# Interaction-kernel staging moved to DMA, with new split schedule and buffer depths

A Trainium2 kernel in raw Bass, reviewed for correctness before it was run.

## The reference

~~~python
import numpy as np
import jax
import jax.numpy as jnp
def _softmax(x, axis=-1):
    return jax.nn.softmax(x, axis=axis)
def _gelu(x):
    return jax.nn.gelu(x, approximate=True)
def _silu(x):
    return jax.nn.silu(x)
def _sigmoid(x):
    return jax.nn.sigmoid(x)
def _layernorm(x, axis=-1, eps=1e-05):
    m = jnp.mean(x, axis=axis, keepdims=True)
    v = jnp.var(x, axis=axis, keepdims=True)
    return (x - m) / jnp.sqrt(v + eps)
def _scatter_add(tgt, idx, src, axis=0):
    return tgt.at[idx].add(src)
def _segment_sum(src, seg, n):
    return jax.ops.segment_sum(src, seg, n)
kernel_name = 'mk_dlrm_tower_d1_rec_r8_09b791'
def setup_inputs(seed: int=0):
    np.random.seed(seed)
    _w = jnp.asarray
    def _rec_inputs():
        import jax
        import jax.numpy as jnp
        _tk = jax.random.key(seed)
        dense_ctx = jax.random.normal(jax.random.fold_in(_tk, 190), (512, 16), jnp.float32)
        ids = jnp.stack([jax.random.randint(jax.random.fold_in(_tk, 200 + f), (512,), 0, v, jnp.int32) for f, v in enumerate([1250, 1000, 125000, 1000, 1000, 12500, 1250, 1000, 12500, 1250, 1250, 1250, 12500, 1000, 12500, 125000, 12500, 125000, 1250, 1000, 1250, 1000, 1000, 1000, 1000, 12500, 1250, 1000, 1000, 12500, 1250, 12500])], axis=1)
        tbl_0 = 0.05 * jax.random.normal(jax.random.fold_in(_tk, 500 + 0), (1250, 64), jnp.float32)
        tbl_1 = 0.05 * jax.random.normal(jax.random.fold_in(_tk, 500 + 1), (1000, 64), jnp.float32)
        tbl_2 = 0.05 * jax.random.normal(jax.random.fold_in(_tk, 500 + 2), (125000, 64), jnp.float32)
        tbl_3 = 0.05 * jax.random.normal(jax.random.fold_in(_tk, 500 + 3), (1000, 64), jnp.float32)
        tbl_4 = 0.05 * jax.random.normal(jax.random.fold_in(_tk, 500 + 4), (1000, 64), jnp.float32)
        tbl_5 = 0.05 * jax.random.normal(jax.random.fold_in(_tk, 500 + 5), (12500, 64), jnp.float32)
        tbl_6 = 0.05 * jax.random.normal(jax.random.fold_in(_tk, 500 + 6), (1250, 64), jnp.float32)
        tbl_7 = 0.05 * jax.random.normal(jax.random.fold_in(_tk, 500 + 7), (1000, 64), jnp.float32)
        tbl_8 = 0.05 * jax.random.normal(jax.random.fold_in(_tk, 500 + 8), (12500, 64), jnp.float32)
        tbl_9 = 0.05 * jax.random.normal(jax.random.fold_in(_tk, 500 + 9), (1250, 64), jnp.float32)
        tbl_10 = 0.05 * jax.random.normal(jax.random.fold_in(_tk, 500 + 10), (1250, 64), jnp.float32)
        tbl_11 = 0.05 * jax.random.normal(jax.random.fold_in(_tk, 500 + 11), (1250, 64), jnp.float32)
        tbl_12 = 0.05 * jax.random.normal(jax.random.fold_in(_tk, 500 + 12), (12500, 64), jnp.float32)
        tbl_13 = 0.05 * jax.random.normal(jax.random.fold_in(_tk, 500 + 13), (1000, 64), jnp.float32)
        tbl_14 = 0.05 * jax.random.normal(jax.random.fold_in(_tk, 500 + 14), (12500, 64), jnp.float32)
        tbl_15 = 0.05 * jax.random.normal(jax.random.fold_in(_tk, 500 + 15), (125000, 64), jnp.float32)
        tbl_16 = 0.05 * jax.random.normal(jax.random.fold_in(_tk, 500 + 16), (12500, 64), jnp.float32)
        tbl_17 = 0.05 * jax.random.normal(jax.random.fold_in(_tk, 500 + 17), (125000, 64), jnp.float32)
        tbl_18 = 0.05 * jax.random.normal(jax.random.fold_in(_tk, 500 + 18), (1250, 64), jnp.float32)
        tbl_19 = 0.05 * jax.random.normal(jax.random.fold_in(_tk, 500 + 19), (1000, 64), jnp.float32)
        tbl_20 = 0.05 * jax.random.normal(jax.random.fold_in(_tk, 500 + 20), (1250, 64), jnp.float32)
        tbl_21 = 0.05 * jax.random.normal(jax.random.fold_in(_tk, 500 + 21), (1000, 64), jnp.float32)
        tbl_22 = 0.05 * jax.random.normal(jax.random.fold_in(_tk, 500 + 22), (1000, 64), jnp.float32)
        tbl_23 = 0.05 * jax.random.normal(jax.random.fold_in(_tk, 500 + 23), (1000, 64), jnp.float32)
        tbl_24 = 0.05 * jax.random.normal(jax.random.fold_in(_tk, 500 + 24), (1000, 64), jnp.float32)
        tbl_25 = 0.05 * jax.random.normal(jax.random.fold_in(_tk, 500 + 25), (12500, 64), jnp.float32)
        tbl_26 = 0.05 * jax.random.normal(jax.random.fold_in(_tk, 500 + 26), (1250, 64), jnp.float32)
        tbl_27 = 0.05 * jax.random.normal(jax.random.fold_in(_tk, 500 + 27), (1000, 64), jnp.float32)
        tbl_28 = 0.05 * jax.random.normal(jax.random.fold_in(_tk, 500 + 28), (1000, 64), jnp.float32)
        tbl_29 = 0.05 * jax.random.normal(jax.random.fold_in(_tk, 500 + 29), (12500, 64), jnp.float32)
        tbl_30 = 0.05 * jax.random.normal(jax.random.fold_in(_tk, 500 + 30), (1250, 64), jnp.float32)
        tbl_31 = 0.05 * jax.random.normal(jax.random.fold_in(_tk, 500 + 31), (12500, 64), jnp.float32)
        _rk = jax.random.fold_in(_tk, 7)
        W_top1 = 0.0441942 * jax.random.normal(jax.random.fold_in(_tk, 801), (512, 512), jnp.float32)
        W_top2 = 0.0441942 * jax.random.normal(jax.random.fold_in(_tk, 802), (512, 256), jnp.float32)
        W_top3 = 0.0625 * jax.random.normal(jax.random.fold_in(_tk, 803), (256, 1), jnp.float32)
        b_top1 = jnp.zeros((512,), jnp.float32)
        b_top2 = jnp.zeros((256,), jnp.float32)
        return (dense_ctx, ids, tbl_0, tbl_1, tbl_2, tbl_3, tbl_4, tbl_5, tbl_6, tbl_7, tbl_8, tbl_9, tbl_10, tbl_11, tbl_12, tbl_13, tbl_14, tbl_15, tbl_16, tbl_17, tbl_18, tbl_19, tbl_20, tbl_21, tbl_22, tbl_23, tbl_24, tbl_25, tbl_26, tbl_27, tbl_28, tbl_29, tbl_30, tbl_31, W_top1, b_top1, W_top2, b_top2, W_top3)
    dense_ctx, ids, tbl_0, tbl_1, tbl_2, tbl_3, tbl_4, tbl_5, tbl_6, tbl_7, tbl_8, tbl_9, tbl_10, tbl_11, tbl_12, tbl_13, tbl_14, tbl_15, tbl_16, tbl_17, tbl_18, tbl_19, tbl_20, tbl_21, tbl_22, tbl_23, tbl_24, tbl_25, tbl_26, tbl_27, tbl_28, tbl_29, tbl_30, tbl_31, W_top1, b_top1, W_top2, b_top2, W_top3 = _rec_inputs()
    def _L0_rec_setup():
        import jax, jax.numpy as jnp
        import numpy as np
        BATCH = 256
        NUM_FIELDS = 32
        EMBED = 64
        NPAIRS = NUM_FIELDS * (NUM_FIELDS - 1) // 2
        ROW, COL = np.triu_indices(NUM_FIELDS, k=1)
        ROW = jnp.asarray(ROW)
        COL = jnp.asarray(COL)
        key = jax.random.key(seed)
        k1, k2 = jax.random.split(key)
        emb_inputs = jax.random.normal(k1, (BATCH, NUM_FIELDS, EMBED), dtype=jnp.float32)
        fan_in = NPAIRS * EMBED
        fan_out = EMBED * EMBED
        std = float(np.sqrt(2.0 / (fan_in + fan_out)))
        kernel = jax.random.normal(k2, (EMBED, NPAIRS, EMBED), dtype=jnp.float32) * std
        return {'emb_inputs': emb_inputs, 'kernel': kernel}
    _L0_rec_all = _L0_rec_setup()
    _L0_rec_in = {k: v for k, v in _L0_rec_all.items() if k in ('kernel',)}
    del _L0_rec_all
    return {'dense_ctx': dense_ctx, 'ids': ids, 'tbl_0': tbl_0, 'tbl_1': tbl_1, 'tbl_2': tbl_2, 'tbl_3': tbl_3, 'tbl_4': tbl_4, 'tbl_5': tbl_5, 'tbl_6': tbl_6, 'tbl_7': tbl_7, 'tbl_8': tbl_8, 'tbl_9': tbl_9, 'tbl_10': tbl_10, 'tbl_11': tbl_11, 'tbl_12': tbl_12, 'tbl_13': tbl_13, 'tbl_14': tbl_14, 'tbl_15': tbl_15, 'tbl_16': tbl_16, 'tbl_17': tbl_17, 'tbl_18': tbl_18, 'tbl_19': tbl_19, 'tbl_20': tbl_20, 'tbl_21': tbl_21, 'tbl_22': tbl_22, 'tbl_23': tbl_23, 'tbl_24': tbl_24, 'tbl_25': tbl_25, 'tbl_26': tbl_26, 'tbl_27': tbl_27, 'tbl_28': tbl_28, 'tbl_29': tbl_29, 'tbl_30': tbl_30, 'tbl_31': tbl_31, 'W_top1': W_top1, 'b_top1': b_top1, 'W_top2': W_top2, 'b_top2': b_top2, 'W_top3': W_top3, 'L0_rec_kernel': _L0_rec_in['kernel']}
def reference(dense_ctx, ids, tbl_0, tbl_1, tbl_2, tbl_3, tbl_4, tbl_5, tbl_6, tbl_7, tbl_8, tbl_9, tbl_10, tbl_11, tbl_12, tbl_13, tbl_14, tbl_15, tbl_16, tbl_17, tbl_18, tbl_19, tbl_20, tbl_21, tbl_22, tbl_23, tbl_24, tbl_25, tbl_26, tbl_27, tbl_28, tbl_29, tbl_30, tbl_31, W_top1, b_top1, W_top2, b_top2, W_top3, L0_rec_kernel):
    import jax
    import jax.numpy as jnp
    def _L0_rec_ref(emb_inputs, kernel):
        import jax, jax.numpy as jnp
        import numpy as np
        BATCH = 256
        NUM_FIELDS = 32
        EMBED = 64
        NPAIRS = NUM_FIELDS * (NUM_FIELDS - 1) // 2
        ROW, COL = np.triu_indices(NUM_FIELDS, k=1)
        ROW = jnp.asarray(ROW)
        COL = jnp.asarray(COL)
        p = emb_inputs[:, ROW]
        q = emb_inputs[:, COL]
        kp = jnp.einsum('bpj,ipj->bpi', p, kernel)
        outputs = jnp.sum(kp * q, axis=-1)
        return outputs[:, None, :]
    e = jnp.stack([tbl_0[ids[:, 0]], tbl_1[ids[:, 1]], tbl_2[ids[:, 2]], tbl_3[ids[:, 3]], tbl_4[ids[:, 4]], tbl_5[ids[:, 5]], tbl_6[ids[:, 6]], tbl_7[ids[:, 7]], tbl_8[ids[:, 8]], tbl_9[ids[:, 9]], tbl_10[ids[:, 10]], tbl_11[ids[:, 11]], tbl_12[ids[:, 12]], tbl_13[ids[:, 13]], tbl_14[ids[:, 14]], tbl_15[ids[:, 15]], tbl_16[ids[:, 16]], tbl_17[ids[:, 17]], tbl_18[ids[:, 18]], tbl_19[ids[:, 19]], tbl_20[ids[:, 20]], tbl_21[ids[:, 21]], tbl_22[ids[:, 22]], tbl_23[ids[:, 23]], tbl_24[ids[:, 24]], tbl_25[ids[:, 25]], tbl_26[ids[:, 26]], tbl_27[ids[:, 27]], tbl_28[ids[:, 28]], tbl_29[ids[:, 29]], tbl_30[ids[:, 30]], tbl_31[ids[:, 31]]], axis=1)
    z = _L0_rec_ref(e, L0_rec_kernel)
    z = z.reshape(z.shape[0], -1)
    h = jnp.concatenate([z, dense_ctx], axis=1)
    h = jnp.maximum(h @ W_top1 + b_top1, 0.0)
    h = jnp.maximum(h @ W_top2 + b_top2, 0.0)
    y = h @ W_top3
    return y
_drawn_inputs = setup_inputs
def setup_inputs(seed=0):
    import zlib
    import numpy as np
    out = dict(_drawn_inputs(seed))
    spreads = {'b_top1': (0.0, 0.1), 'b_top2': (0.0, 0.1)}
    factors = {'tbl_0': 8.0,
     'tbl_1': 8.0,
     'tbl_2': 8.0,
     'tbl_3': 8.0,
     'tbl_4': 8.0,
     'tbl_5': 8.0,
     'tbl_6': 8.0,
     'tbl_7': 8.0,
     'tbl_8': 8.0,
     'tbl_9': 8.0,
     'tbl_10': 8.0,
     'tbl_11': 8.0,
     'tbl_12': 8.0,
     'tbl_13': 8.0,
     'tbl_14': 8.0,
     'tbl_15': 8.0,
     'tbl_16': 8.0,
     'tbl_17': 8.0,
     'tbl_18': 8.0,
     'tbl_19': 8.0,
     'tbl_20': 8.0,
     'tbl_21': 8.0,
     'tbl_22': 8.0,
     'tbl_23': 8.0,
     'tbl_24': 8.0,
     'tbl_25': 8.0,
     'tbl_26': 8.0,
     'tbl_27': 8.0,
     'tbl_28': 8.0,
     'tbl_29': 8.0,
     'tbl_30': 8.0,
     'tbl_31': 8.0,
     'L0_rec_kernel': 8.0}
    for name, (base, spread) in spreads.items():
        noise = np.random.default_rng([zlib.crc32(name.encode()), seed]).standard_normal(out[name].shape)
        drawn = base * np.exp(spread * noise) if base else spread * noise
        out[name] = jnp.asarray(drawn.astype(out[name].dtype))
    for name, factor in factors.items():
        out[name] = (out[name] * factor).astype(out[name].dtype)
    return out
~~~

## The kernel before

This version passed the check below.

~~~python
from contextlib import ExitStack
import concourse.bass as bass
from concourse import mybir
F32 = mybir.dt.float32
F32R = mybir.dt.float32r
I32 = mybir.dt.int32
ALU = mybir.AluOpType
ACT = mybir.ActivationFunctionType
P = 128
FIELDS = 32
D = 64
B = 512
HB = B // 2
BT, HBT = B // P, HB // P
DENSE = 16
STAGES = FIELDS // 2
PAIRS = FIELDS * (FIELDS - 1) // 2
H1, H2 = 512, 256
KC1, KC2, NC1, NC2 = 4, H1 // P, H1 // P, H2 // P
CHUNK_PAIRS = STAGES
CHUNKS = PAIRS // CHUNK_PAIRS
BLOCKS_PER_CHUNK = CHUNK_PAIRS // 4
HALF_COLS = CHUNK_PAIRS // 2 * D
K_BUFS = 2
GATHER_BUFS = 4
PARTS_BUFS = 2
MOVING_BUFS = 3
PSUM_BUFS = 3
PROD_BUFS = 5
LAG = 2
AHEAD = 4
EARLY = 4
Z_TILES = 64
def pair_index(r, c):
    return r * (FIELDS - 1) - r * (r - 1) // 2 + c - r - 1
def pair_order():
    pairs = [pair_index(2 * l, 2 * l + 1) for l in range(STAGES)]
    for l in range(STAGES):
        for k in range(l):
            for c in (2 * l, 2 * l + 1):
                pairs += [pair_index(2 * k, c), pair_index(2 * k + 1, c)]
    return pairs
def visits():
    first = [(0, l) for l in range(STAGES)]
    second = [(1, l) for l in range(STAGES)]
    return first[:-2] + [second[0], first[-2], second[1], first[-1]] + second[2:]
def steps():
    order, starts = [], []
    for v, (_, l) in enumerate(visits()):
        starts.append(len(order))
        order += [("blocks", v, k, min(2, l - k)) for k in range(0, l, 2)] + [("diagonal", v)]
    places = []
    for v in range(len(starts)):
        earliest = starts[v - 1] if 0 < v < STAGES - 2 else starts[max(0, v - MOVING_BUFS + 1)]
        places.append(max(earliest, starts[v] - AHEAD))
    for v in reversed(range(len(starts))):
        order.insert(places[v], ("fields", v))
    return order
def tiles_of(step):
    if step[0] == "blocks":
        return [(k, f) for k in range(step[2], step[2] + step[3]) for f in (0, 1)]
    return [(None, 1)] if step[0] == "diagonal" else []
def z_row(t, h):
    return P * (t // Z_TILES) + 32 * (t % 4) + 16 * h + (t % Z_TILES) // 4
def z_layout():
    rows, spare, t = [0] * (PAIRS + DENSE), [], 0
    for l in range(STAGES):
        for k in range(l):
            for f in (0, 1):
                for h in (0, 1):
                    rows[z_row(t, h)] = pair_index(2 * k + h, 2 * l + f)
                t += 1
        rows[z_row(t, 0)] = pair_index(2 * l, 2 * l + 1)
        rows[z_row(t, 1)] = PAIRS + l
        spare.append((l, z_row(t, 1)))
        t += 1
    return rows, spare
def split_schedule(order):
    before = {0: [0, 1]}
    n = 2
    for v, count in enumerate([2, 2, 2, 2, 3, 3, 3, 3, 2, 2, 2, 2, 1]):
        before.setdefault(order.index(("diagonal", v)) + 1, []).extend(range(n, n + count))
        n += count
    assert n == CHUNKS
    return before
class Sum:
    def __init__(self, half, tiles, after):
        self.half, self.tiles, self.after = half, tiles, after
def sum_groups(order):
    groups = []
    for half in (0, 1):
        tiles = [(i, at) for i, s in enumerate(order) if visits()[s[1]][0] == half for at in range(len(tiles_of(s)))]
        now = []
        for t, (i, at) in enumerate(tiles):
            now.append((t, i, at))
            if len(now) == 4 or t + 1 == len(tiles) or tiles[t + 1][0] > now[0][1] + 3:
                groups.append(Sum(half, now, i + LAG))
                now = []
    return sorted(groups, key=lambda g: (g.after, g.half))
def build(nc, dense_t, ids, tables, k_chunks, w1, w2, b1_b2_w3, out):
    order, visit = steps(), visits()
    split_before = split_schedule(order)
    _, spare_rows = z_layout()
    products = [i for i, s in enumerate(order) if s[0] != "fields"]
    product_no = {i: n for n, i in enumerate(products)}
    visit_products = [1 + max(product_no[i] for i in products if order[i][1] == v) for v in range(len(visit))]
    visit_no = {hl: v for v, hl in enumerate(visit)}
    groups = sum_groups(order)
    last_group = {i: n for n, g in enumerate(groups) for _, i, _ in g.tiles}
    blocks = [(l, k) for l in range(STAGES) for k in range(l)]
    z_group = {KC1 * g.half + t // Z_TILES: n for n, g in enumerate(groups) for t, _, _ in g.tiles
               if t % Z_TILES == Z_TILES - 1}
    z_after = {groups[n].after: c for c, n in z_group.items()}
    with ExitStack() as ctx:
        def sb(name, shape, dt=F32):
            return ctx.enter_context(nc.sbuf_tensor(name, shape, dt))
        def sem(name):
            return ctx.enter_context(nc.semaphore(name))
        ids_sb = sb("ids_sb", [P, BT, FIELDS], I32)
        gathered = sb("gathered", [P, GATHER_BUFS, HBT, 2, D])
        k_raw = sb("k_raw", [P, K_BUFS, HALF_COLS])
        k_parts = sb("k_parts", [P, K_BUFS, 2, HALF_COLS], F32R)
        k_split = sb("k_split", [P, CHUNKS * CHUNK_PAIRS * D + D], F32R)
        e_pair = sb("e_pair", [P, STAGES + EARLY, HB])
        e_parts = sb("e_parts", [P, PARTS_BUFS, 2, HB], F32R)
        e_moving = sb("e_moving", [P, MOVING_BUFS, 2, 2, HB], F32R)
        prod = sb("prod", [P, PROD_BUFS, 4, HB])
        select = sb("select", [P, 16, 32])
        ident = sb("ident", [P, P])
        z_sb = sb("z_sb", [P, KC1, B])
        columns = sb("columns", [P, NC1 + 2 * NC2])
        b1_sb = columns[:, 0:NC1]
        b2_sb = columns[:, NC1:NC1 + NC2]
        w3_sb = columns[:, NC1 + NC2:]
        w1_sb = k_parts[:].bitcast(F32).rearrange("p a w c -> p (a w c)").rearrange("p (c n) -> p c n", c=KC1)
        w2_sb = k_raw[:].rearrange("p a c -> p (a c)").rearrange("p (c n) -> p c n", c=KC2)
        spare = e_pair[:].rearrange("p k b -> p (k b)").rearrange("p (c b) -> p c b", b=B)
        h1_sb = spare[:, 0:NC1, :]
        h2_sb = spare[:, NC1:NC1 + NC2, :]
        y_sb = spare[0:1, NC1 + NC2, :]
        slots = [ctx.enter_context(nc.psum_tensor(f"slot{i}", [P, 2 * B], F32)) for i in range(PSUM_BUFS)]
        z_ps = [ctx.enter_context(nc.psum_tensor(f"z_ps{i}", [P, B], F32)) for i in range(2)]
        ids_in = sem("ids_in")
        k_raw_in = [sem(f"k_raw_in{i}") for i in range(K_BUFS)]
        k_lo_in = [sem(f"k_lo_in{i}") for i in range(K_BUFS)]
        gather_in = [sem(f"gather_in{i}") for i in range(GATHER_BUFS)]
        weights_in = sem("weights_in")
        dense_in = [sem(f"dense_in{c}") for c in range(2 * KC1)]
        y_out = sem("y_out")
        zeros_made = sem("zeros_made")
        consts_made = sem("consts_made")
        select_made = sem("select_made")
        k_hi_made = sem("k_hi_made")
        k_hi_moved = sem("k_hi_moved")
        k_lo_made = sem("k_lo_made")
        fields_turned = sem("fields_turned")
        e_hi_made = sem("e_hi_made")
        e_pair_made = sem("e_pair_made")
        e_lo_made = sem("e_lo_made")
        e_moved = sem("e_moved")
        forms_made = sem("forms_made")
        products_made = sem("products_made")
        sums_made = sem("sums_made")
        z_copied = sem("z_copied")
        h1_summed = sem("h1_summed")
        h1_made = [sem(f"h1_made{i}") for i in range(2)]
        h2_summed = sem("h2_summed")
        h2_made = sem("h2_made")
        y_summed = sem("y_summed")
        y_copied = sem("y_copied")
        def k_place(n):
            return k_split[:, n * 2 * HALF_COLS:(n + 1) * 2 * HALF_COLS]
        def k_landed(eng, n):
            eng.wait_ge(k_lo_in[n % K_BUFS], 32 * (n // K_BUFS + 1))
        def pair_place(half, k):
            return STAGES + k if half and k < EARLY else k
        def free_slot(eng, i):
            if i < PSUM_BUFS:
                return
            old = order[i - PSUM_BUFS]
            if old[0] == "fields":
                eng.wait_ge(e_pair_made, old[1] + 1)
            else:
                eng.wait_ge(products_made, product_no[i - PSUM_BUFS] + 1)
        def h_ps(n):
            return slots[(len(order) + n // 2) % PSUM_BUFS][:, (n % 2) * B:(n % 2 + 1) * B]
        block = ctx.enter_context(nc.Block())
        @block.sync
        def _(sp):
            def move(to, of):
                return sp.dma_start(to.bitcast(F32), of.bitcast(F32))
            def load(n):
                if n >= K_BUFS:
                    sp.wait_ge(k_lo_made, n - K_BUFS + 1)
                    sp.wait_ge(k_hi_moved, n - K_BUFS + 1)
                sp.dma_start(k_raw[:, n % K_BUFS, :], k_chunks[n]).then_inc(k_raw_in[n % K_BUFS], 16)
            def bring_k(n):
                sp.wait_ge(k_lo_made, n + 1)
                for h in (0, 1):
                    move(k_place(n)[D:P, h * HALF_COLS:(h + 1) * HALF_COLS],
                         k_parts[h * D:(h + 1) * D, n % K_BUFS, 1, :]).then_inc(k_lo_in[n % K_BUFS], 16)
            def dense(c):
                half, kc = divmod(c, KC1)
                sp.wait_ge(z_copied, c + 1)
                for l, row in spare_rows:
                    if row // P == kc:
                        sp.dma_start(z_sb[row % P:row % P + 1, kc, half * HB:(half + 1) * HB],
                                     dense_t[l:l + 1, half * HB:(half + 1) * HB]).then_inc(dense_in[c], 16)
            sp.dma_start(ids_sb[:], ids.rearrange("(t p) f -> p t f", p=P)).then_inc(ids_in, 16)
            for n in range(K_BUFS):
                load(n)
            for i in range(len(order) + LAG):
                for n in split_before.get(i, []):
                    bring_k(n)
                    if n + K_BUFS < CHUNKS:
                        load(n + K_BUFS)
                if i < len(order) and order[i] == ("diagonal", visit_no[1, STAGES - 4]):
                    for n in range(CHUNKS - K_BUFS, CHUNKS):
                        k_landed(sp, n)
                    sp.wait_ge(k_hi_moved, CHUNKS)
                    sp.dma_start(w1_sb, w1.rearrange("(c p) n -> p c n", p=P)).then_inc(weights_in, 16)
                    sp.dma_start(w2_sb, w2.rearrange("(c p) n -> p c n", p=P)).then_inc(weights_in, 16)
                    sp.dma_start(columns[:], b1_b2_w3).then_inc(weights_in, 16)
                if i in z_after:
                    dense(z_after[i])
            sp.wait_ge(y_copied, 1)
            sp.dma_start(out.rearrange("b o -> o b"), y_sb).then_inc(y_out, 16)
            sp.wait_ge(y_out, 16)
        @block.gpsimd
        def _(pool):
            nc.gpsimd.memset(ident[:], 0.0).then_inc(zeros_made, 1)
            pool.wait_ge(zeros_made, 1)
            nc.gpsimd.affine_select(out=ident[:], in_=ident[:], compare_op=ALU.not_equal, fill=1.0, base=0,
                                    pattern=[[-1, P]], channel_multiplier=1).then_inc(consts_made, 1)
            pool.wait_ge(ids_in, 16)
            for v, (half, l) in enumerate(visit):
                if v >= GATHER_BUFS:
                    pool.wait_ge(fields_turned, v - GATHER_BUFS + 1)
                for f in (0, 1):
                    for t in range(HBT):
                        field = 2 * l + f
                        nc.gpsimd.indirect_dma_start(
                            gathered[:, v % GATHER_BUFS, t, f, :], None, tables[field],
                            bass.IndirectOffsetOnAxis(ap=ids_sb[:, half * HBT + t, field:field + 1], axis=0),
                        ).then_inc(gather_in[v % GATHER_BUFS], 16)
        @block.scalar
        def _(act):
            def k_hi(n):
                act.wait_ge(k_raw_in[n % K_BUFS], 16 * (n // K_BUFS + 1))
                if n >= K_BUFS:
                    k_landed(act, n - K_BUFS)
                nc.scalar.copy(k_parts[:, n % K_BUFS, 0, :], k_raw[:, n % K_BUFS, :]).then_inc(k_hi_made, 1)
                for h in (0, 1):
                    last = nc.scalar.copy(k_place(n)[0:D, h * HALF_COLS:(h + 1) * HALF_COLS],
                                          k_raw[h * D:(h + 1) * D, n % K_BUFS, :])
                last.then_inc(k_hi_moved, 1)
            def fields(i, v):
                half, l = visit[v]
                ps = slots[i % PSUM_BUFS][:, 0:HB]
                act.wait_ge(fields_turned, v + 1)
                nc.scalar.copy(e_parts[:, v % PARTS_BUFS, 0, :], ps).then_inc(e_hi_made, 1)
                if half and l >= EARLY:
                    act.wait_ge(products_made, visit_products[visit_no[0, STAGES - 1]])
                nc.scalar.copy(e_pair[:, pair_place(half, l), :], ps).then_inc(e_pair_made, 1)
                act.wait_ge(e_hi_made, v + 1)
                if v >= MOVING_BUFS:
                    act.wait_ge(forms_made, visit_products[v - MOVING_BUFS])
                for which in (0, 1):
                    if which == 1:
                        act.wait_ge(e_lo_made, v + 1)
                    for f in (0, 1):
                        for h in (0, 1):
                            nc.scalar.copy(e_moving[h * D:(h + 1) * D, v % MOVING_BUFS, f, which, :],
                                           e_parts[f * D:(f + 1) * D, v % PARTS_BUFS, which, :]).then_inc(e_moved, 1)
            for i in range(len(order) + LAG):
                for n in split_before.get(i, []):
                    k_hi(n)
                if i < len(order) and order[i][0] == "fields":
                    fields(i, order[i][1])
                if i in z_after:
                    c = z_after[i]
                    half, kc = divmod(c, KC1)
                    act.wait_ge(sums_made, z_group[c] + 1)
                    nc.scalar.copy(z_sb[:, kc, half * HB:(half + 1) * HB], z_ps[c % 2][:, 0:HB]).then_inc(z_copied, 1)
            act.wait_ge(weights_in, 3 * 16)
            for n in range(0, NC1, 2):
                act.wait_ge(h1_summed, n + 1)
                nc.scalar.activation(h1_sb[:, n, :], h_ps(n), ACT.Relu, bias=b1_sb[:, n:n + 1]).then_inc(h1_made[0], 1)
            act.wait_ge(h2_summed, 1)
            nc.scalar.activation(h2_sb[:, 0, :], h_ps(NC1), ACT.Relu, bias=b2_sb[:, 0:1]).then_inc(h2_made, 1)
            act.wait_ge(y_summed, 1)
            nc.scalar.copy(y_sb, z_ps[0][0:1, :]).then_inc(y_copied, 1)
        @block.vector
        def _(dve):
            nc.vector.memset(select[:], 0.0).then_inc(select_made, 1)
            flat = select[:].rearrange("p s m -> p (s m)")
            dve.wait_ge(select_made, 1)
            nc.vector.memset(flat[0:D, 0:16 * 32:33], 1.0).then_inc(select_made, 1)
            nc.vector.memset(flat[D:P, 16:16 * 32:33], 1.0).then_inc(select_made, 1)
            def k_lo(n):
                dve.wait_ge(k_hi_made, n + 1)
                nc.vector.tensor_tensor(k_parts[:, n % K_BUFS, 1, :], k_raw[:, n % K_BUFS, :],
                                        k_parts[:, n % K_BUFS, 0, :], ALU.subtract).then_inc(k_lo_made, 1)
            def fields_lo(v):
                dve.wait_ge(e_pair_made, v + 1)
                if v >= PARTS_BUFS:
                    dve.wait_ge(e_moved, 8 * (v - PARTS_BUFS + 1))
                nc.vector.tensor_tensor(e_parts[:, v % PARTS_BUFS, 1, :], e_pair[:, pair_place(*visit[v]), :],
                                        e_parts[:, v % PARTS_BUFS, 0, :], ALU.subtract).then_inc(e_lo_made, 1)
            def product(i):
                n, step = product_no[i], order[i]
                half, l = visit[step[1]]
                ps = slots[i % PSUM_BUFS][:].rearrange("p (t b) -> p t b", b=HB)
                to = prod[:, n % PROD_BUFS, :, :]
                dve.wait_ge(forms_made, n + 1)
                if n >= PROD_BUFS:
                    dve.wait_ge(sums_made, last_group[products[n - PROD_BUFS]] + 1)
                if step[0] == "blocks":
                    k, count = step[2:]
                    dve.wait_ge(e_pair_made, visit_no[half, k + count - 1] + 1)
                    at = pair_place(half, k)
                    nc.vector.tensor_tensor(
                        to[:, 0:2 * count, :].rearrange("p (k f) b -> p k f b", f=2),
                        ps[:, 0:2 * count, :].rearrange("p (k f) b -> p k f b", f=2),
                        e_pair[:, at:at + count, :].unsqueeze(2).broadcast_to([P, count, 2, HB]),
                        ALU.mult).then_inc(products_made, 1)
                else:
                    dve.wait_ge(e_pair_made, step[1] + 1)
                    nc.vector.tensor_tensor(to[0:D, 0, :], ps[0:D, 0, :], e_pair[0:D, pair_place(half, l), :],
                                            ALU.mult).then_inc(products_made, 1)
            waiting = None
            for i in range(len(order)):
                for n in split_before.get(i, []):
                    k_lo(n)
                if order[i][0] == "fields":
                    if waiting is not None:
                        fields_lo(waiting)
                    waiting = order[i][1]
                    if order[i + 1][1] == waiting:
                        fields_lo(waiting)
                        waiting = None
                else:
                    product(i)
                    if waiting is not None:
                        fields_lo(waiting)
                        waiting = None
            dve.wait_ge(weights_in, 3 * 16)
            for n in range(1, NC1, 2):
                dve.wait_ge(h1_summed, n + 1)
                nc.vector.tensor_scalar(h1_sb[:, n, :], h_ps(n), b1_sb[:, n:n + 1], 0.0, ALU.add,
                                        ALU.max).then_inc(h1_made[1], 1)
            dve.wait_ge(h2_summed, 2)
            nc.vector.tensor_scalar(h2_sb[:, 1, :], h_ps(NC1 + 1), b2_sb[:, 1:2], 0.0, ALU.add,
                                    ALU.max).then_inc(h2_made, 1)
        @block.tensor
        def _(pe):
            def turn(i, v):
                pe.wait_ge(gather_in[v % GATHER_BUFS], 2 * HBT * 16 * (v // GATHER_BUFS + 1))
                free_slot(pe, i)
                for t in range(HBT):
                    rows = gathered[:, v % GATHER_BUFS, t, :, :].rearrange("p f d -> p (f d)")
                    last = nc.tensor.transpose(slots[i % PSUM_BUFS][:, t * P:(t + 1) * P], rows, ident[:])
                last.then_inc(fields_turned, 1)
            def forms(i):
                step = order[i]
                v, (half, l) = step[1], visit[step[1]]
                free_slot(pe, i)
                pe.wait_ge(e_moved, 8 * (v + 1))
                for at, (k, f) in enumerate(tiles_of(step)):
                    pair = l if k is None else CHUNK_PAIRS + 4 * blocks.index((l, k)) + 2 * f
                    if half == 0 and f == 0 or k is None:
                        k_landed(pe, pair // CHUNK_PAIRS)
                        pe.wait_ge(k_hi_moved, (pair + 1) // CHUNK_PAIRS + 1)
                    ps = slots[i % PSUM_BUFS][:, at * HB:(at + 1) * HB]
                    weights = k_split[:, pair * D:(pair + 2) * D]
                    for which in (0, 1):
                        last = nc.tensor.matmul(ps, weights, e_moving[:, v % MOVING_BUFS, f, which, :],
                                                start=(which == 0), stop=(which == 1), skip_group_check=True)
                last.then_inc(forms_made, 1)
            def sums(n):
                group = groups[n]
                pe.wait_ge(products_made, product_no[group.tiles[-1][1]] + 1)
                for t, i, at in group.tiles:
                    c, u = KC1 * group.half + t // Z_TILES, t % Z_TILES
                    if c >= 2 and u == 0:
                        pe.wait_ge(z_copied, c - 1)
                    rows = P if order[i][0] == "blocks" else D
                    g = 32 * (t % 4)
                    last = nc.tensor.matmul(z_ps[c % 2][g:g + 32, 0:HB], select[0:rows, u // 4, :],
                                            prod[0:rows, product_no[i] % PROD_BUFS, at, :],
                                            start=(u < 4), stop=(u >= Z_TILES - 4), skip_group_check=True)
                last.then_inc(sums_made, 1)
            pe.wait_ge(consts_made, 1)
            pe.wait_ge(select_made, 3)
            for i in range(len(order) + LAG):
                if i < len(order):
                    if order[i][0] == "fields":
                        turn(i, order[i][1])
                    else:
                        forms(i)
                for n, group in enumerate(groups):
                    if group.after == i:
                        sums(n)
            pe.wait_ge(weights_in, 3 * 16)
            pe.wait_ge(products_made, len(products))
            for kcs in ((0, 1, 2), (3,)):
                pe.wait_ge(z_copied, KC1 + kcs[-1] + 1)
                for kc in kcs:
                    for c in (kc, KC1 + kc):
                        pe.wait_ge(dense_in[c], 16 * sum(row // P == kc for _, row in spare_rows))
                for n in range(NC1):
                    for kc in kcs:
                        last = nc.tensor.matmul(h_ps(n), w1_sb[:, kc, n * P:(n + 1) * P], z_sb[:, kc, :],
                                                start=(kc == 0), stop=(kc == KC1 - 1))
                    if kcs[-1] == KC1 - 1:
                        last.then_inc(h1_summed, 1)
            for kc in range(KC2):
                pe.wait_ge(h1_made[kc % 2], kc // 2 + 1)
                for m in range(NC2):
                    last = nc.tensor.matmul(h_ps(NC1 + m), w2_sb[:, kc, m * P:(m + 1) * P], h1_sb[:, kc, :],
                                            start=(kc == 0), stop=(kc == KC2 - 1))
                    if kc == KC2 - 1:
                        last.then_inc(h2_summed, 1)
            pe.wait_ge(h2_made, NC2)
            for m in range(NC2):
                last = nc.tensor.matmul(z_ps[0][0:1, :], w3_sb[:, m:m + 1], h2_sb[:, m, :],
                                        start=(m == 0), stop=(m == NC2 - 1))
            last.then_inc(y_summed, 1)
def kernel(**inputs):
    import numpy as np
    import concourse.bacc as bacc
    from concourse.bass_utils import run_bass_kernel_spmd
    arrays = {name: np.ascontiguousarray(a) for name, a in inputs.items()}
    laid = {f"tbl_{f}": arrays[f"tbl_{f}"] for f in range(FIELDS)}
    laid["ids"] = arrays["ids"]
    laid["dense_t"] = np.ascontiguousarray(arrays["dense_ctx"].T)
    k = arrays["L0_rec_kernel"][:, pair_order(), :].reshape(D, CHUNKS, 2, HALF_COLS)
    laid["k_chunks"] = np.ascontiguousarray(k.transpose(1, 2, 0, 3).reshape(CHUNKS, P, HALF_COLS))
    laid["w1"] = np.ascontiguousarray(arrays["W_top1"][z_layout()[0]])
    laid["w2"] = arrays["W_top2"]
    vectors = [arrays[n].reshape(-1, P) for n in ("b_top1", "b_top2", "W_top3")]
    laid["b1_b2_w3"] = np.ascontiguousarray(np.concatenate(vectors).T)
    nc = bacc.Bacc("TRN2", target_bir_lowering=False, num_devices=1)
    ap = {n: nc.dram_tensor(n, a.shape, mybir.dt.from_np(a.dtype), kind="ExternalInput").ap() for n, a in laid.items()}
    out = nc.dram_tensor("y", (B, 1), F32, kind="ExternalOutput").ap()
    build(nc, ap["dense_t"], ap["ids"], [ap[f"tbl_{f}"] for f in range(FIELDS)], ap["k_chunks"],
          ap["w1"], ap["w2"], ap["b1_b2_w3"], out)
    r = run_bass_kernel_spmd(nc, [laid], core_ids=[0])
    return r.results[0]["y"]
~~~

## The change

The change takes work off ScalarE. The rounded high half of each interaction-kernel chunk now travels from `k_parts` to `k_split` by DMA beside the low half, so one semaphore array, `k_in`, covers both. Chunk splits are spread over the product steps of the first fourteen visits instead of bunched after each diagonal. A third chunk buffer is paid for with fewer gather and product buffers, and fields are turned earlier (`AHEAD = 5`).

~~~diff
--- before.py
+++ after.py
@@ -20,16 +20,16 @@
 CHUNK_PAIRS = STAGES
 CHUNKS = PAIRS // CHUNK_PAIRS
 BLOCKS_PER_CHUNK = CHUNK_PAIRS // 4
 HALF_COLS = CHUNK_PAIRS // 2 * D
-K_BUFS = 2
-GATHER_BUFS = 4
+K_BUFS = 3
+GATHER_BUFS = 2
 PARTS_BUFS = 2
 MOVING_BUFS = 3
 PSUM_BUFS = 3
-PROD_BUFS = 5
+PROD_BUFS = 4
 LAG = 2
-AHEAD = 4
+AHEAD = 5
 EARLY = 4
 Z_TILES = 64
 def pair_index(r, c):
     return r * (FIELDS - 1) - r * (r - 1) // 2 + c - r - 1
@@ -77,11 +77,13 @@
     return rows, spare
 def split_schedule(order):
     before = {0: [0, 1]}
     n = 2
-    for v, count in enumerate([2, 2, 2, 2, 3, 3, 3, 3, 2, 2, 2, 2, 1]):
-        before.setdefault(order.index(("diagonal", v)) + 1, []).extend(range(n, n + count))
-        n += count
+    for v, count in enumerate([1, 1, 1, 1, 2, 2, 2, 2, 2, 3, 3, 3, 3, 3]):
+        mine = [i for i, s in enumerate(order) if s[1] == v and s[0] != "fields"]
+        for j in range(count):
+            before.setdefault(mine[j * len(mine) // count] + 1, []).append(n)
+            n += 1
     assert n == CHUNKS
     return before
 class Sum:
     def __init__(self, half, tiles, after):
@@ -131,28 +133,27 @@
         columns = sb("columns", [P, NC1 + 2 * NC2])
         b1_sb = columns[:, 0:NC1]
         b2_sb = columns[:, NC1:NC1 + NC2]
         w3_sb = columns[:, NC1 + NC2:]
-        w1_sb = k_parts[:].bitcast(F32).rearrange("p a w c -> p (a w c)").rearrange("p (c n) -> p c n", c=KC1)
-        w2_sb = k_raw[:].rearrange("p a c -> p (a c)").rearrange("p (c n) -> p c n", c=KC2)
+        w1_sb = k_parts[:, 0:2, :, :].bitcast(F32).rearrange("p a w c -> p (a w c)").rearrange("p (c n) -> p c n", c=KC1)
+        w2_sb = k_raw[:, 0:2, :].rearrange("p a c -> p (a c)").rearrange("p (c n) -> p c n", c=KC2)
         spare = e_pair[:].rearrange("p k b -> p (k b)").rearrange("p (c b) -> p c b", b=B)
         h1_sb = spare[:, 0:NC1, :]
         h2_sb = spare[:, NC1:NC1 + NC2, :]
         y_sb = spare[0:1, NC1 + NC2, :]
         slots = [ctx.enter_context(nc.psum_tensor(f"slot{i}", [P, 2 * B], F32)) for i in range(PSUM_BUFS)]
         z_ps = [ctx.enter_context(nc.psum_tensor(f"z_ps{i}", [P, B], F32)) for i in range(2)]
         ids_in = sem("ids_in")
         k_raw_in = [sem(f"k_raw_in{i}") for i in range(K_BUFS)]
-        k_lo_in = [sem(f"k_lo_in{i}") for i in range(K_BUFS)]
+        k_in = [sem(f"k_in{i}") for i in range(K_BUFS)]
         gather_in = [sem(f"gather_in{i}") for i in range(GATHER_BUFS)]
         weights_in = sem("weights_in")
         dense_in = [sem(f"dense_in{c}") for c in range(2 * KC1)]
         y_out = sem("y_out")
         zeros_made = sem("zeros_made")
         consts_made = sem("consts_made")
         select_made = sem("select_made")
         k_hi_made = sem("k_hi_made")
-        k_hi_moved = sem("k_hi_moved")
         k_lo_made = sem("k_lo_made")
         fields_turned = sem("fields_turned")
         e_hi_made = sem("e_hi_made")
         e_pair_made = sem("e_pair_made")
@@ -170,9 +171,9 @@
         y_copied = sem("y_copied")
         def k_place(n):
             return k_split[:, n * 2 * HALF_COLS:(n + 1) * 2 * HALF_COLS]
         def k_landed(eng, n):
-            eng.wait_ge(k_lo_in[n % K_BUFS], 32 * (n // K_BUFS + 1))
+            eng.wait_ge(k_in[n % K_BUFS], 64 * (n // K_BUFS + 1))
         def pair_place(half, k):
             return STAGES + k if half and k < EARLY else k
         def free_slot(eng, i):
             if i < PSUM_BUFS:
@@ -191,15 +192,15 @@
                 return sp.dma_start(to.bitcast(F32), of.bitcast(F32))
             def load(n):
                 if n >= K_BUFS:
                     sp.wait_ge(k_lo_made, n - K_BUFS + 1)
-                    sp.wait_ge(k_hi_moved, n - K_BUFS + 1)
                 sp.dma_start(k_raw[:, n % K_BUFS, :], k_chunks[n]).then_inc(k_raw_in[n % K_BUFS], 16)
             def bring_k(n):
                 sp.wait_ge(k_lo_made, n + 1)
-                for h in (0, 1):
-                    move(k_place(n)[D:P, h * HALF_COLS:(h + 1) * HALF_COLS],
-                         k_parts[h * D:(h + 1) * D, n % K_BUFS, 1, :]).then_inc(k_lo_in[n % K_BUFS], 16)
+                for which in (0, 1):
+                    for h in (0, 1):
+                        move(k_place(n)[which * D:(which + 1) * D, h * HALF_COLS:(h + 1) * HALF_COLS],
+                             k_parts[h * D:(h + 1) * D, n % K_BUFS, which, :]).then_inc(k_in[n % K_BUFS], 16)
             def dense(c):
                 half, kc = divmod(c, KC1)
                 sp.wait_ge(z_copied, c + 1)
                 for l, row in spare_rows:
@@ -216,9 +217,8 @@
                         load(n + K_BUFS)
                 if i < len(order) and order[i] == ("diagonal", visit_no[1, STAGES - 4]):
                     for n in range(CHUNKS - K_BUFS, CHUNKS):
                         k_landed(sp, n)
-                    sp.wait_ge(k_hi_moved, CHUNKS)
                     sp.dma_start(w1_sb, w1.rearrange("(c p) n -> p c n", p=P)).then_inc(weights_in, 16)
                     sp.dma_start(w2_sb, w2.rearrange("(c p) n -> p c n", p=P)).then_inc(weights_in, 16)
                     sp.dma_start(columns[:], b1_b2_w3).then_inc(weights_in, 16)
                 if i in z_after:
@@ -249,12 +249,8 @@
                 act.wait_ge(k_raw_in[n % K_BUFS], 16 * (n // K_BUFS + 1))
                 if n >= K_BUFS:
                     k_landed(act, n - K_BUFS)
                 nc.scalar.copy(k_parts[:, n % K_BUFS, 0, :], k_raw[:, n % K_BUFS, :]).then_inc(k_hi_made, 1)
-                for h in (0, 1):
-                    last = nc.scalar.copy(k_place(n)[0:D, h * HALF_COLS:(h + 1) * HALF_COLS],
-                                          k_raw[h * D:(h + 1) * D, n % K_BUFS, :])
-                last.then_inc(k_hi_moved, 1)
             def fields(i, v):
                 half, l = visit[v]
                 ps = slots[i % PSUM_BUFS][:, 0:HB]
                 act.wait_ge(fields_turned, v + 1)
@@ -369,9 +365,8 @@
                 for at, (k, f) in enumerate(tiles_of(step)):
                     pair = l if k is None else CHUNK_PAIRS + 4 * blocks.index((l, k)) + 2 * f
                     if half == 0 and f == 0 or k is None:
                         k_landed(pe, pair // CHUNK_PAIRS)
-                        pe.wait_ge(k_hi_moved, (pair + 1) // CHUNK_PAIRS + 1)
                     ps = slots[i % PSUM_BUFS][:, at * HB:(at + 1) * HB]
                     weights = k_split[:, pair * D:(pair + 2) * D]
                     for which in (0, 1):
                         last = nc.tensor.matmul(ps, weights, e_moving[:, v % MOVING_BUFS, f, which, :],
~~~

## The check

The check is the build for the chip, then a run in the instruction-level simulator with its race detector on. The run must end, and the outputs must be finite and agree with the reference within bounds. The ways it can end:

A. it passes
B. a data race: two accesses to the same memory (SBUF, PSUM or DRAM) that nothing orders, a PSUM bank conflict among them
C. a semaphore race: a wait that different increments can meet, or an increment or clear that is not ordered with a wait and can change what the wait sees
D. deadlock or hang: instructions wait on each other for ever, whether the build finds the cycle, the simulator stops, or the run times out
E. NaN or inf turns up in an output or on the way
F. wrong values: finite, but they differ from the reference by more than the check allows
G. a read of memory that was never written or still holds another tile's data, or an access out of bounds
H. the build refuses the kernel: no space, an operand or instruction that the hardware rules do not allow, or a check of the builder such as low-precision accumulation
I. the chip stops the program with an error

## The review, before the run

**Space.** `gathered` shrinks by 2048 bytes per partition and `prod` by 4096. `k_raw` grows by 2048 and `k_parts` by 4096. The total stays at 212,256 bytes, the size that already built. `k_parts[:, 0:2, :, :]` gives 2048 columns for `w1_sb` and `k_raw[:, 0:2, :]` gives 1024 for `w2_sb`, both as needed.

**Chunk semaphores.** `bring_k` issues four DMAs of 16, so 64 per chunk, matching `64 * (n // K_BUFS + 1)`. Chunk n+3 uses the same semaphore. It is issued after `k_lo_made`, which follows `k_hi(n+3)`, which follows `k_landed(act, n)`. Increments of two chunks therefore cannot mix.

**`k_parts` and `k_raw` reuse.**
- `k_hi(n)` waits for all four DMAs of chunk n-3. `k_lo(n)` inherits that through `k_hi_made`.
- `load(n)` now waits only on `k_lo_made`. DVE waited on `k_hi_made` first, and ScalarE no longer reads `k_raw` after that increment, so dropping `k_hi_moved` is sound.
- The weight loads wait for chunks 28, 29 and 30, the last users of buffers 1, 2 and 0.

**PE reads of `k_split`.** Block pairs are even, so `pair` and `pair + 1` share a chunk. Diagonal 15 also reads the first 64 columns of chunk 1 and no longer names it. PE already waited for chunk 1 at visit 1, so this is ordered.

**Chunk supply.** The counts sum to 29, plus two at index 0, making 31. Visit l needs chunks up to 1 + (l(l+1)/2 - 1)//4:
- l=6 needs 6, and 9 are split before it.
- l=9 needs 12 of 15; l=13 needs 23 of 27; l=15 needs 30 of 30.

No form waits for a chunk scheduled later.

**Split against deferred `fields_lo`.** A split directly after a fields step would deadlock. DVE would sit in `k_lo` while ScalarE sat in `fields` waiting for `e_lo_made`. Every new split index after 0 is `mine[...] + 1`, so the preceding step is a product. DVE has then run `fields_lo(waiting)` and cleared it.

**Fields placement.** With `AHEAD = 5`, `earliest` still keeps fields v after all forms of visit v-3, so the `e_moving` wait is met. Fields 20 lands at product place 83, just after half 0's last product (82), which it waits for.

**`PROD_BUFS = 4`, the least trusted place.** Product n waits for the last sum group of product n-4. A group spans at most three order positions past its first, so its last tile precedes product n and its sum runs no later than PE index i+1.
- The tight case is product 75 at index 93. It waits for the group of tiles 224–227, which straddles visit 16 (`after` = 94).
- PE must pass `forms(93)`, `forms(94)` and the half-1 group at 93. Their `free_slot` waits name products 72 and 73, and the sum itself needs product 74. All precede product 75, so it clears.

**z banks.** Tile 191 closes column group 2 at index 78. Half 1's first tile is summed at 81, after `z_copied` can reach 3. Later pairs are far apart.

**Gathers.** `GATHER_BUFS = 2` gives 64 increments per visit and waits up to 1024. Visit v is issued after `fields_turned` reaches v-1, which frees both the buffer and the semaphore's previous value.

**Layout, dtype and numerics.** `which=0` writes rows 0:64 from the same `h` halves the ScalarE copies used. The F32 bitcast moves already rounded bits, as the low half did before. One residual doubt is that `k_split` now has only F32-typed DMA writers, should a builder rule want a float32r producer. The low rows already passed that way.

**PSUM.** Three two-bank slots and two z banks still fill eight banks. `free_slot` orders reuse by index, whatever the order of steps.

Chances: A 0.87, B 0.03, C 0.01, D 0.04, E 0.005, F 0.01, G 0.01, H 0.02, I 0.005.

Forecast: A

## The result

The version passed the check.

## Why

The version passed, so each ordering below held in that run. The shortened variants named here are not run.

**The rounded half now travels by DMA.** Readers used to wait on both `k_lo_in` and `k_hi_moved`; now `k_in` alone stands for the whole chunk. `bring_k` issues four DMAs of 16, and `k_landed` asks for `64 * (n // K_BUFS + 1)`. Both halves are finished before the first DMA, because `sp.wait_ge(k_lo_made, n + 1)` follows DVE's `dve.wait_ge(k_hi_made, n + 1)`. Had the factor stayed at 32, TensorE could have read `k_split` before all four blocks had landed.

**Increments of two chunks cannot mix.** Chunk n+3 shares chunk n's semaphore. Its DMAs wait for `k_lo(n+3)`, which waits for `k_hi(n+3)`, which first runs `k_landed(act, n - K_BUFS)` for chunk n. The same wait protects both halves of `k_parts` from being overwritten while a DMA reads them.

**`k_raw` reuse.** ScalarE's only remaining read of a chunk is the copy that raises `k_hi_made`, and DVE waits on that before `k_lo`. `sp.wait_ge(k_lo_made, n - K_BUFS + 1)` therefore covers both readers. In the earlier version two more ScalarE copies read `k_raw`, so `k_hi_moved` was needed there.

**Split places.** Every new place is `mine[j * len(mine) // count] + 1`, directly after a product, when DVE has already run its deferred `fields_lo`. Without the `+ 1`, the split of visit 0 would fall at index 2, right behind fields 1 at index 1.
- On ScalarE, `fields(1, 1)` comes before `k_hi` of index 2. On DVE, `k_lo` of index 2 comes before `product(2)` and `fields_lo(1)`.
- ScalarE would wait for `e_lo_made` and DVE for `k_hi_made`, each held behind the other.

**Chunk feed.** SP, ScalarE and DVE all handle `split_before.get(i, [])` first at each index. The load for chunk n is issued with the split of chunk n-3. SP can stop in `dense`, first at index 34, when column group 0 closes. The sum it waits for needs no form past that index, and the chunks of the forms up to it were brought earlier. The counts give 2 + 29 = 31 chunks.

**`PROD_BUFS = 4`.** The break test `tiles[t + 1][0] > now[0][1] + 3` keeps a group's last tile within three positions of its first. Product n lies at least four positions after product n-4, so the group it waits for never contains product n. Tiles 224–227 use the whole allowance: tile 224 is at index 89 (product 71) and the other three at index 92 (product 74). With three buffers, product 74 would wait for a group that contains its own tiles, and the kernel would deadlock.

**Gathers and fields.** With two buffers, gather v waits for `fields_turned` to reach v-1, after the turn that read the buffer. `AHEAD = 5` is still floored by `max(earliest, starts[v] - AHEAD)`.

**Space and values.** SBUF stays at 212,256 bytes per partition. The DMA moves bits that ScalarE had already rounded into an F32R tile, so the operands should equal the earlier ones.

The pass does not show whether the change is faster, nor which waits have slack. It also does not separate an F32-typed DMA writer being legal from its merely going unchecked by the builder.

## On a chip

The skill's page on DMA bandwidth and descriptors says a DMA's engines finish independently and only the full count proves that the data has landed, which the 64-per-chunk wait respects by the code. Real completion times, the resulting speed, and the chip's float32r rounding were not tested; on the last, nothing is shown.

## The review in hindsight

The forecast was right. The deciding step was the bound in the `PROD_BUFS` paragraph: "its last tile precedes product n and its sum runs no later than PE index i+1". It was then tested at product 75, where the group of tiles 224–227 uses the whole allowance. The split paragraph was the second strong step, since it named the exact wait cycle that the `+ 1` avoids.

One gap is real. "No form waits for a chunk scheduled later" settles the order of the plan, but not whether SP can carry it out. SP also stops in `dense` at `sp.wait_ge(z_copied, c + 1)`, and index 34 falls in the middle of the new split stream. The review did not trace that wait against later `bring_k` calls, nor `k_hi` against its load. Both close from the code: splits come first at each index, and a load is issued three chunks ahead.

The phrase "9 are split before it" is also loose. The chunks split by then are numbers 0 to 9, which is ten.

## What to carry to other kernels

When a copy moves from a compute engine to a DMA, recount the increments per buffer, and prove that the next user of the same semaphore cannot start before the full count has been reached. When a ring buffer is made shallower and its consumer works in groups, check that no group a producer waits for can contain that producer's own output. When work is rescheduled across in-order engines, compare its place with each engine's deferred work, and include the queue that issues the DMAs.
